# First full version of a hand-synchronised pre-norm layer: hyperbolic-distance causal attention with spike gating, then a dequantised SwiGLU feed-forward

A Trainium2 kernel in raw Bass, reviewed for correctness before it was run.

## The reference

~~~python
import numpy as np
import jax
import jax.numpy as jnp
def _softmax(x, axis=-1):
    return jax.nn.softmax(x, axis=axis)
def _gelu(x):
    return jax.nn.gelu(x, approximate=True)
def _silu(x):
    return jax.nn.silu(x)
def _sigmoid(x):
    return jax.nn.sigmoid(x)
def _layernorm(x, axis=-1, eps=1e-05):
    m = jnp.mean(x, axis=axis, keepdims=True)
    v = jnp.var(x, axis=axis, keepdims=True)
    return (x - m) / jnp.sqrt(v + eps)
def _scatter_add(tgt, idx, src, axis=0):
    return tgt.at[idx].add(src)
def _segment_sum(src, seg, n):
    return jax.ops.segment_sum(src, seg, n)
kernel_name = 'mk_seq_preln_d1_jaxref_r8_1b57e4'
def setup_inputs(seed: int=0):
    np.random.seed(seed)
    _w = jnp.asarray
    def _L0_attn_setup():
        import jax, jax.numpy as jnp
        import numpy as np
        B, T, C, H = (4, 128, 128, 16)
        D = C // H
        def _expmap0_split(u):
            mink = -u[..., :1] ** 2 + jnp.sum(u[..., 1:] ** 2, axis=-1, keepdims=True)
            nomin = jnp.sqrt(jnp.maximum(mink, 1e-08))
            time = jnp.cosh(nomin)
            space = jnp.sinh(nomin) * u[..., 1:] / nomin
            return (time, space)
        key = jax.random.key(seed)
        ks = jax.random.split(key, 6)
        s = 1.0 / np.sqrt(C)
        return {'x': jax.random.normal(ks[0], (B, T, C), jnp.float32), 'W_qkv': jax.random.normal(ks[1], (C, 3 * C), jnp.float32) * s, 'b_qkv': jnp.zeros((3 * C,), jnp.float32), 'W_out': jax.random.normal(ks[2], (C, C), jnp.float32) * s, 'b_out': jnp.zeros((C,), jnp.float32), 'w_sur': jax.random.normal(ks[3], (C,), jnp.float32) * s, 'b_sur': jnp.zeros((), jnp.float32), 'threshold': jnp.float32(0.5)}
    _L0_attn_in = _L0_attn_setup()
    def _L0_ffn_setup():
        import jax, jax.numpy as jnp
        import numpy as np
        DIM = 128
        HIDDEN = 384
        SCALE = 1.0 / 127.0
        def _dequant(w_int, dtype):
            return w_int.astype(dtype) * jnp.asarray(SCALE, dtype)
        key = jax.random.key(seed)
        k_x, k_g, k_u, k_d = jax.random.split(key, 4)
        x = jax.random.normal(k_x, (4, 256, DIM), dtype=jnp.float32)
        w_gate = jax.random.randint(k_g, (HIDDEN, DIM), -127, 128, dtype=jnp.int32)
        w_up = jax.random.randint(k_u, (HIDDEN, DIM), -127, 128, dtype=jnp.int32)
        w_down = jax.random.randint(k_d, (DIM, HIDDEN), -127, 128, dtype=jnp.int32)
        return {'x': x, 'w_gate': w_gate, 'w_up': w_up, 'w_down': w_down}
    _L0_ffn_in = _L0_ffn_setup()
    _d = {'L0_attn_x': _L0_attn_in['x'], 'L0_attn_W_qkv': _L0_attn_in['W_qkv'], 'L0_attn_b_qkv': _L0_attn_in['b_qkv'], 'L0_attn_W_out': _L0_attn_in['W_out'], 'L0_attn_b_out': _L0_attn_in['b_out'], 'L0_attn_w_sur': _L0_attn_in['w_sur'], 'L0_attn_b_sur': _L0_attn_in['b_sur'], 'L0_attn_threshold': _L0_attn_in['threshold'], 'L0_ffn_w_gate': _L0_ffn_in['w_gate'], 'L0_ffn_w_up': _L0_ffn_in['w_up'], 'L0_ffn_w_down': _L0_ffn_in['w_down']}
    _x0 = _d['L0_attn_x']
    _d['L0_attn_x'] = jax.random.normal(jax.random.fold_in(jax.random.key(seed), 1), (2, 1024, 128), dtype=_x0.dtype)
    del _x0
    return _d
def reference(L0_attn_x, L0_attn_W_qkv, L0_attn_b_qkv, L0_attn_W_out, L0_attn_b_out, L0_attn_w_sur, L0_attn_b_sur, L0_attn_threshold, L0_ffn_w_gate, L0_ffn_w_up, L0_ffn_w_down):
    def _L0_attn_ref(x, W_qkv, b_qkv, W_out, b_out, w_sur, b_sur, threshold):
        import jax, jax.numpy as jnp
        import numpy as np
        B, T, C, H = (4, 128, 128, 16)
        D = C // H
        def _expmap0_split(u):
            mink = -u[..., :1] ** 2 + jnp.sum(u[..., 1:] ** 2, axis=-1, keepdims=True)
            nomin = jnp.sqrt(jnp.maximum(mink, 1e-08))
            time = jnp.cosh(nomin)
            space = jnp.sinh(nomin) * u[..., 1:] / nomin
            return (time, space)
        Bx, Tx, Cx = x.shape
        importance = jax.nn.sigmoid(jnp.einsum('btc,c->bt', x, w_sur) + b_sur)
        spikes = (importance > threshold).astype(x.dtype)
        spike_mask = spikes[:, None, :, None]
        qkv = x @ W_qkv + b_qkv
        qkv = qkv.reshape(Bx, Tx, 3, H, D).transpose(2, 0, 3, 1, 4)
        q, k, v = (qkv[0], qkv[1], qkv[2])
        tq, sq = _expmap0_split(q)
        tk, sk = _expmap0_split(k)
        neg_inner = jnp.einsum('bhie,bhje->bhij', tq, tk) - jnp.einsum('bhid,bhjd->bhij', sq, sk)
        dist = jnp.arccosh(jnp.maximum(neg_inner, 1.0 + 1e-07))
        scores = -dist ** 2 / np.sqrt(D)
        causal = jnp.tril(jnp.ones((Tx, Tx), dtype=bool))
        scores = jnp.where(causal[None, None], scores, -jnp.inf)
        attn = jax.nn.softmax(scores, axis=-1) * spike_mask
        y = jnp.einsum('bhij,bhjd->bhid', attn, v)
        y = y.transpose(0, 2, 1, 3).reshape(Bx, Tx, Cx)
        return y @ W_out + b_out
    def _L0_ffn_ref(x, w_gate, w_up, w_down):
        import jax, jax.numpy as jnp
        import numpy as np
        DIM = 128
        HIDDEN = 384
        SCALE = 1.0 / 127.0
        def _dequant(w_int, dtype):
            return w_int.astype(dtype) * jnp.asarray(SCALE, dtype)
        wg = _dequant(w_gate, x.dtype)
        wu = _dequant(w_up, x.dtype)
        wd = _dequant(w_down, x.dtype)
        gate = jnp.einsum('bsd,hd->bsh', x, wg)
        up = jnp.einsum('bsd,hd->bsh', x, wu)
        h = jax.nn.silu(gate) * up
        return jnp.einsum('bsh,dh->bsd', h, wd)
    x = L0_attn_x
    x = x + _L0_attn_ref(_layernorm(x, axis=-1), L0_attn_W_qkv, L0_attn_b_qkv, L0_attn_W_out, L0_attn_b_out, L0_attn_w_sur, L0_attn_b_sur, L0_attn_threshold)
    x = x + _L0_ffn_ref(_layernorm(x, axis=-1), L0_ffn_w_gate, L0_ffn_w_up, L0_ffn_w_down)
    return x
_drawn_inputs = setup_inputs
def setup_inputs(seed=0):
    import zlib
    import numpy as np
    out = dict(_drawn_inputs(seed))
    spreads = {'L0_attn_b_qkv': (0.0, 0.1), 'L0_attn_b_out': (0.0, 0.1)}
    factors = {}
    for name, (base, spread) in spreads.items():
        noise = np.random.default_rng([zlib.crc32(name.encode()), seed]).standard_normal(out[name].shape)
        drawn = base * np.exp(spread * noise) if base else spread * noise
        out[name] = jnp.asarray(drawn.astype(out[name].dtype))
    for name, factor in factors.items():
        out[name] = (out[name] * factor).astype(out[name].dtype)
    return out
~~~

## The kernel

A first version; none has passed the check yet.

The kernel runs the whole layer in one block with explicit semaphores. It splits the lifted q and k into three bf16 parts so that scores come from one 64-row bf16 matmul. It masks by accumulating 1e35 on the diagonal block, and evaluates arccosh as twice a log of two square roots over a packed triangular buffer. Eight groups of four heads are software-pipelined: the next group's scores and clamps run under the current group's exponentials and value matmuls. The tail reuses the attention buffers for the output projection, second layer norm, gate/up, SiLU and down projection.

~~~python
import numpy as np
import concourse.bass as bass
from concourse import mybir
from contextlib import ExitStack
fp32 = mybir.dt.float32
bf16 = mybir.dt.bfloat16
i32 = mybir.dt.int32
ALU = mybir.AluOpType
ACT = mybir.ActivationFunctionType
AX = mybir.AxisListType
P = 128
B, T, C, H, HID = 2, 1024, 128, 16, 384
D = C // H
NT = T // P
TT = B * NT
U = 4
G = B * H // U
QUADS = H // U
BANK = 512
OFF = [t * (t + 1) // 2 * P for t in range(NT + 1)]
FU = OFF[NT]
FB = FU + NT
VW = D + 1
PARTS = 3
ROWS = 64
NTB, NPT = 2, 4
CH = [(c, jt) for c in range(2) for jt in range(4 * c + 4)]
NCH = len(CH)
EPS_LN = 1e-5
ONE_EPS = float(np.float32(1.0 + 1e-7))
MASKED = 1e35
SIGMA = 2.0 ** 0.5
NW = 3 * C + 1
HB = HID // P
COSH = [1 / 2, 1 / 24, 1 / 720, 1 / 40320, 1 / 3628800]
SINH = [1 / 6, 1 / 120, 1 / 5040, 1 / 362880, 1 / 39916800]
def layer(nc, x, w_qkv, b_qkv, w_out, b_out, w_sur, b_sur, threshold, w_gate, w_up, w_down, out):
    with ExitStack() as ctx:
        def sb(name, shape, dt=fp32):
            return ctx.enter_context(nc.sbuf_tensor(name, shape, dt))
        def sem(name):
            return ctx.enter_context(nc.semaphore(name))
        parts = nc.dram_tensor("qk_parts", [2, B * H, PARTS * D, T], bf16, kind="Internal").ap()
        Z = sb("Z", [P, U, FB])
        X = sb("X", [P, 2, FB])
        xres = sb("xres", [P, TT, C])
        Y = sb("Y", [P, TT, C])
        V9 = sb("V9", [P, G, NT * U * VW])
        Vg = sb("Vg", [P, NT, U, VW])
        PT = sb("PT", [P, NPT, BANK])
        Qs = sb("Qs", [P, 2, T], bf16)
        Ks = sb("Ks", [P, 2, T], bf16)
        Dg = sb("Dg", [P, 2, NT, P], bf16)
        yS = sb("yS", [P, T])
        W = sb("W", [P, NW])
        Wb = sb("Wb", [P, NW])
        Wo = sb("Wo", [P, C])
        bo = sb("bo", [P, C])
        thr = sb("thr", [P, 1])
        wint = sb("wint", [P, 3 * HB, P], i32)
        wT = sb("wT", [P, 3 * HB, P])
        ident = sb("ident", [P, P])
        identb = sb("identb", [P, P], bf16)
        nident = sb("nident", [P, P])
        onesb = sb("onesb", [P, P], bf16)
        maskb = sb("maskb", [P, P], bf16)
        epsln = sb("epsln", [P, 1])
        mhalf = sb("mhalf", [P, 1])
        phalf = sb("phalf", [P, 1])
        st6 = sb("st6", [P, TT, 6])
        mv = sb("mv", [P, TT, 2])
        sd = sb("sd", [P, TT])
        rstd = sb("rstd", [P, TT])
        sur = sb("sur", [P, TT])
        sg = sb("sg", [P, TT])
        spike = sb("spike", [P, G, NT])
        den = sb("den", [P, NT, U])
        PS = ctx.enter_context(nc.psum_tensor("PS", [P, 8, BANK], fp32))
        uq = X[:, 0, 0:TT * 2 * C].rearrange("p (t c) -> p t c", t=TT)
        usq = X[:, 1, 0:TT * 2 * C]
        wf = Y[:].rearrange("p t c -> p (t c)")[:, 0:3 * HB * P]
        xn = X[:, 1, 0:TT * C].rearrange("p (t c) -> p t c", t=TT)
        xnT = Z[:, 0, 0:TT * P]
        split = Z[:, 2:4, 0:PARTS * B * T // 2].bitcast(bf16).rearrange("p s (n t) -> p s n t", n=PARTS)
        small = [Z[:, 0, TT * P + 512 * i:TT * P + 512 * (i + 1)] for i in range(5)] + \
                [Z[:, 1, 512 * i:512 * (i + 1)] for i in range(9)]
        mk, mc, n0, rn, n2, ex, ei, ch, sh, co, p1, p2, cs, tmp = small
        msk = tmp.bitcast(i32)
        rem = PT
        x1 = Z[:, 0, 0:TT * C].rearrange("p (t c) -> p t c", t=TT)
        yT = Z[:, 1, 0:TT * P]
        xn2 = Z[:, 2, 0:TT * C].rearrange("p (t c) -> p t c", t=TT)
        xn2T = Z[:, 3, 0:TT * P]
        sil = X[:, 0, 0:2 * BANK].rearrange("p (n t) -> p n t", n=2)
        hT = X[:, 1, 0:2 * HB * BANK].rearrange("p (n a t) -> p n a t", n=2, a=HB)
        res = X[:, 0, 2 * BANK:4 * BANK].rearrange("p (n t c) -> p n t c", n=2, t=4)
        x_in = [sem(f"x_in{n}") for n in range(4)]
        w_in, wo_in, wi_in = sem("w_in"), sem("wo_in"), sem("wi_in")
        consts, wf_ready = sem("consts"), sem("wf_ready")
        dve_s, pool_s = sem("dve_s"), sem("pool_s")
        var_ready, sd_ready, xn_ready, tr_ready, tr_copied = (sem(n) for n in (
            "var_ready", "sd_ready", "xn_ready", "tr_ready", "tr_copied"))
        qkv_ready, qkv_used, usq_ready, mk_ready, root_ready, n2_ready, ex_ready, hat_ready = (sem(n) for n in (
            "qkv_ready", "qkv_used", "usq_ready", "mk_ready", "root_ready", "n2_ready", "ex_ready", "hat_ready"))
        sur_ready, sg_ready = sem("sur_ready"), sem("sg_ready")
        hatT_ready, h1_ready, r1_ready, h2_ready, h3_ready = (sem(n) for n in (
            "hatT_ready", "h1_ready", "r1_ready", "h2_ready", "h3_ready"))
        stored = sem("stored")
        stacks = [sem(f"stacks{u}") for u in range(U)]
        z_ready, z_used, roots_ready, sum_ready, log_ready, sq_ready, diag_ready, v_ready = (sem(n) for n in (
            "z_ready", "z_used", "roots_ready", "sum_ready", "log_ready", "sq_ready", "diag_ready", "v_ready"))
        t_ready, p_ready, pv_done, o_saved, yT_ready, den_step, y_norm = (sem(n) for n in (
            "t_ready", "p_ready", "pv_done", "o_saved", "yT_ready", "den_step", "y_norm"))
        e_yT, e_yTc, e_at, e_x1, e_var, e_sd, e_xn, e_xT, e_xTc, e_gu, e_sil, e_h, e_dn, e_res, e_out = (
            sem("e_" + n) for n in ("yT", "yTc", "at", "x1", "var", "sd", "xn", "xT", "xTc", "gu", "sil", "h",
                                    "dn", "res", "out"))
        block = ctx.enter_context(nc.Block())
        @block.sync
        def _(sp):
            xt = x.rearrange("b (t p) c -> p (b t) c", p=P)
            for n in range(4):
                sp.dma_start(xres[:, 4 * n:4 * n + 4, :], xt[:, 4 * n:4 * n + 4, :]).then_inc(x_in[n], 16)
            sp.dma_start(wint[:, 0:HB, :], w_gate.rearrange("(a p) d -> p a d", p=P)).then_inc(wi_in, 16)
            sp.dma_start(wint[:, HB:2 * HB, :], w_up.rearrange("(a p) d -> p a d", p=P)).then_inc(wi_in, 16)
            sp.dma_start(wint[:, 2 * HB:3 * HB, :], w_down.rearrange("d (a h) -> d a h", a=HB)).then_inc(wi_in, 16)
            for b in range(B):
                sp.wait_ge(h3_ready, 4 * (b + 1))
                for s in range(2):
                    for n in range(PARTS):
                        sp.dma_start(
                            parts[s, b * H:(b + 1) * H, n * D:(n + 1) * D, :],
                            split[:, s, n, b * T:(b + 1) * T]).then_inc(stored, 16)
            def load_stacks(n, u):
                r0, pr = ROWS * (u % 2), u // 2
                for first, reps, part in ((0, 3, 0), (24, 3, 1), (48, 2, 2)):
                    src = parts[0, bass.ds(n, 1), part * D:(part + 1) * D, :].rearrange("o d t -> (o d) t")
                    for rep in range(reps):
                        a = r0 + first + rep * D
                        sp.dma_start(Qs[a:a + D, pr, :], src).then_inc(stacks[u], 16)
                for first, rows in ((0, 24), (24, 24), (48, 16)):
                    src = parts[1, bass.ds(n, 1), 0:rows, :].rearrange("o d t -> (o d) t")
                    sp.dma_start(Ks[r0 + first:r0 + first + rows, pr, :], src).then_inc(stacks[u], 16)
            sp.wait_ge(stored, 16 * 2 * PARTS * B)
            for u in range(U):
                load_stacks(u, u)
            with sp.Fori(0, G - 1) as g:
                for u in range(U):
                    sp.wait_ge(z_ready, g * (U * NT) + (u + 1) * NT)
                    load_stacks(g * U + (U + u), u)
        NSTK = 11 * 16
        @block.gpsimd
        def _(pool):
            nc.gpsimd.memset(ident[:], 0.0).then_inc(pool_s, 1)
            nc.gpsimd.memset(maskb[:], 0.0).then_inc(pool_s, 1)
            nc.gpsimd.memset(V9[:], 1.0).then_inc(consts, 1)
            nc.gpsimd.memset(onesb[:], 1.0).then_inc(consts, 1)
            pool.wait_ge(pool_s, 2)
            nc.gpsimd.affine_select(out=ident[:], in_=ident[:], compare_op=ALU.not_equal, fill=1.0, base=0,
                                    pattern=[[-1, P]], channel_multiplier=1).then_inc(pool_s, 1)
            nc.gpsimd.affine_select(out=maskb[:], in_=maskb[:], compare_op=ALU.is_ge, fill=MASKED, base=0,
                                    pattern=[[-1, P]], channel_multiplier=1).then_inc(consts, 1)
            pool.wait_ge(pool_s, 3)
            nc.gpsimd.tensor_copy(identb[:], ident[:]).then_inc(consts, 1)
            nc.gpsimd.tensor_scalar(nident[:], ident[:], -1.0, 0.0, ALU.mult, ALU.add).then_inc(consts, 1)
            pool.wait_ge(wi_in, 48)
            nc.gpsimd.tensor_scalar(wf, wint[:].rearrange("p a d -> p (a d)"),
                                    float(np.float32(1.0 / 127.0)), 0.0, ALU.mult, ALU.add).then_inc(wf_ready, 1)
            with pool.Fori(0, G) as g:
                pool.wait_ge(pv_done, g * (U * NCH))
                pool.wait_ge(qkv_used, TT)
                nc.gpsimd.tensor_copy(Vg[:].rearrange("p t u w -> p (t u w)"),
                                      V9[:].rearrange("p g w -> p (g w)")[:, bass.ds(g * (NT * U * VW), NT * U * VW)]
                                      ).then_inc(v_ready, 1)
                for u in range(U):
                    pool.wait_ge(sq_ready, g * U + (u + 1))
                    pool.wait_ge(t_ready, g * (U * NCH) + NCH * max(u - 1, 0))
                    nc.gpsimd.tensor_tensor(
                        Dg[:, u % 2], nident[:].unsqueeze(1).to_broadcast([P, NT, P]),
                        Z[:, u, FU:FB].unsqueeze(2).to_broadcast([P, NT, P]), ALU.mult).then_inc(diag_ready, 1)
        @block.scalar
        def _(act):
            act.dma_start(W[:, 0:3 * C], w_qkv).then_inc(w_in, 16)
            act.dma_start(W[:, 3 * C:NW], w_sur.unsqueeze(1)).then_inc(w_in, 16)
            act.dma_start(Wb[:, 0:3 * C], b_qkv.partition_broadcast(P)).then_inc(w_in, 16)
            act.dma_start(Wb[:, 3 * C:NW], b_sur.partition_broadcast(P)).then_inc(w_in, 16)
            act.dma_start(thr[:], threshold.partition_broadcast(P)).then_inc(w_in, 16)
            act.dma_start(Wo[:], w_out).then_inc(wo_in, 16)
            act.dma_start(bo[:], b_out.partition_broadcast(P)).then_inc(wo_in, 16)
            act.wait_ge(var_ready, 1)
            nc.scalar.activation(sd[:], mv[:, :, 1], ACT.Sqrt, bias=epsln[:]).then_inc(sd_ready, 1)
            for n in range(4):
                act.wait_ge(tr_ready, n + 1)
                nc.scalar.copy(xnT[:, n * BANK:(n + 1) * BANK], PS[:, n % 2, :]).then_inc(tr_copied, 1)
            for n in range(3):
                act.wait_ge(tr_ready, n + 5)
                nc.scalar.copy(wT[:, HB * n:HB * (n + 1), :].rearrange("p a d -> p (a d)"),
                               PS[:, n % 2, 0:HID]).then_inc(tr_copied, 1)
            for b in range(B):
                act.wait_ge(qkv_used, NT * (b + 1))
                w = NT * 2 * C
                nc.scalar.activation(usq[:, b * w:(b + 1) * w],
                                     uq[:, b * NT:(b + 1) * NT, :].rearrange("p t c -> p (t c)"),
                                     ACT.Square).then_inc(usq_ready, 1)
            act.wait_ge(mk_ready, 1)
            nc.scalar.activation(n0, mk, ACT.Sqrt).then_inc(root_ready, 1)
            act.wait_ge(n2_ready, 1)
            nc.scalar.activation(ex, n2, ACT.Exp, scale=0.5).then_inc(ex_ready, 1)
            act.wait_ge(sur_ready, 1)
            nc.scalar.activation(sg[:], sur[:], ACT.Exp, scale=-1.0).then_inc(sg_ready, 1)
            for k in range(8):
                n, s = k // 2, k % 2
                act.wait_ge(hatT_ready, k + 1)
                nc.scalar.copy(split[:, s, 0, n * BANK:(n + 1) * BANK], PS[:, k % 4, :]).then_inc(h1_ready, 1)
                act.wait_ge(r1_ready, k + 1)
                nc.scalar.copy(split[:, s, 1, n * BANK:(n + 1) * BANK], rem[:, k % 2, :]).then_inc(h2_ready, 1)
            def log(g, u):
                act.wait_ge(sum_ready, g * U + (u + 1))
                nc.scalar.activation(Z[:, u, :], Z[:, u, :], ACT.Ln).then_inc(log_ready, 1)
            def exps(g, u):
                for k, (c, jt) in enumerate(CH):
                    n = u * NCH + k
                    w = BANK - max(jt - 4 * c, 0) * P
                    act.wait_ge(t_ready, g * (U * NCH) + (n + 1))
                    act.wait_ge(pv_done, g * (U * NCH) + max(n + 1 - NPT, 0))
                    nc.scalar.activation(PT[:, n % NPT, BANK - w:BANK], PS[:, 4 + n % NTB, BANK - w:BANK], ACT.Exp,
                                         scale=-SIGMA).then_inc(p_ready, 1)
            with act.Fori(0, G) as g:
                for u in range(U):
                    act.wait_ge(z_used, g * (U * NT) + (u + 1) * NT)
                    if u >= 2:
                        act.wait_ge(sum_ready, g * U + (u - 1))
                    nc.scalar.activation(X[:, u % 2, :], Z[:, u, :], ACT.Sqrt, scale=0.5, bias=mhalf[:])
                    nc.scalar.activation(Z[:, u, :], Z[:, u, :], ACT.Sqrt, scale=0.5, bias=phalf[:]
                                         ).then_inc(roots_ready, 1)
                log(g, 0)
                log(g, 1)
                log(g, 2)
                exps(g, 0)
                log(g, 3)
                exps(g, 1)
                exps(g, 2)
                exps(g, 3)
            for n in range(4):
                act.wait_ge(e_yT, n + 1)
                nc.scalar.copy(yT[:, n * BANK:(n + 1) * BANK], PS[:, n % 2, :]).then_inc(e_yTc, 1)
            act.wait_ge(e_var, 1)
            nc.scalar.activation(sd[:], mv[:, :, 1], ACT.Sqrt, bias=epsln[:]).then_inc(e_sd, 1)
            for n in range(4):
                act.wait_ge(e_xT, n + 1)
                nc.scalar.copy(xn2T[:, n * BANK:(n + 1) * BANK], PS[:, n % 2, :]).then_inc(e_xTc, 1)
                for a in range(HB):
                    k = n * HB + a
                    act.wait_ge(e_gu, k + 1)
                    if k >= 2:
                        act.wait_ge(e_h, k - 1)
                    nc.scalar.activation(sil[:, k % 2, :], PS[:, 2 + 2 * (k % 2), :], ACT.Silu).then_inc(e_sil, 1)
            ot = out.rearrange("b (t p) c -> p (b t) c", p=P)
            for n in range(4):
                act.wait_ge(e_res, n + 1)
                act.dma_start(ot[:, 4 * n:4 * n + 4, :], res[:, n % 2]).then_inc(e_out, 16)
            act.wait_ge(e_out, 64)
        @block.vector
        def _(dve):
            steps = [0]
            def step(ins):
                steps[0] += 1
                ins.then_inc(dve_s, 1)
                dve.wait_ge(dve_s, steps[0])
            nc.vector.memset(epsln[:], EPS_LN)
            nc.vector.memset(mhalf[:], -0.5)
            nc.vector.memset(phalf[:], 0.5)
            nc.vector.memset(PS[:, 6:8, :], 0.0)
            for t in range(TT):
                if t % 4 == 0:
                    dve.wait_ge(x_in[t // 4], 16)
                last = nc.vector.bn_stats(st6[:, t, :], xres[:, t, :])
            step(last)
            for t in range(TT):
                last = nc.vector.bn_aggr(mv[:, t, :], st6[:, t, :])
            last.then_inc(var_ready, 1)
            dve.wait_ge(sd_ready, 1)
            step(nc.vector.reciprocal(rstd[:], sd[:]))
            for t in range(TT):
                last = nc.vector.tensor_scalar(xn[:, t, :], xres[:, t, :], mv[:, t, 0:1], rstd[:, t:t + 1],
                                               ALU.subtract, ALU.mult).then_inc(xn_ready, 1)
            dve.wait_ge(w_in, 80)
            dve.wait_ge(consts, 2)
            v9 = V9[:].rearrange("p (b q) (t u w) -> p b q t u w", b=B, t=NT, u=U)
            for t in range(TT):
                pq = PS[:, 2 + t % 4, :]
                dve.wait_ge(qkv_ready, t + 1)
                nc.vector.tensor_tensor(uq[:, t, :], pq[:, 0:2 * C], Wb[:, 0:2 * C], ALU.add)
                nc.vector.tensor_tensor(v9[:, t // NT, :, t % NT, :, 0:D],
                                        pq[:, 2 * C:3 * C].rearrange("p (q u d) -> p q u d", q=QUADS, u=U),
                                        Wb[:, 2 * C:3 * C].rearrange("p (q u d) -> p q u d", q=QUADS, u=U), ALU.add)
                nc.vector.tensor_tensor(sur[:, t:t + 1], pq[:, 3 * C:NW], Wb[:, 3 * C:NW],
                                        ALU.add).then_inc(qkv_used, 1)
            dve.wait_ge(wo_in, 32)
            nc.vector.tensor_tensor(xres[:], xres[:], bo[:].unsqueeze(1).to_broadcast([P, TT, C]),
                                    ALU.add).then_inc(sur_ready, 1)
            us = usq.rearrange("p (m d) -> p m d", d=D)
            dve.wait_ge(usq_ready, 2)
            step(nc.vector.tensor_reduce(mk, us[:, :, 1:D], AX.X, ALU.add))
            step(nc.vector.tensor_tensor(mk, mk, us[:, :, 0], ALU.subtract))
            nc.vector.tensor_scalar(mk, mk, 1e-8, None, ALU.max).then_inc(mk_ready, 1)
            dve.wait_ge(mk_ready, 1)
            step(nc.vector.tensor_scalar(mc, mk, 1.0, None, ALU.min))
            for dst, cf in ((p1, COSH), (p2, SINH)):
                step(nc.vector.tensor_scalar(dst, mc, cf[-1], None, ALU.mult))
                for c in cf[-2::-1]:
                    step(nc.vector.scalar_tensor_tensor(dst, dst, c, mc, ALU.add, ALU.mult))
                step(nc.vector.tensor_scalar(dst, dst, 1.0, None, ALU.add))
            dve.wait_ge(root_ready, 1)
            step(nc.vector.reciprocal(rn, n0))
            step(nc.vector.tensor_tensor(rn, rn, mk, ALU.mult))
            nc.vector.tensor_tensor(n2, rn, n0, ALU.add).then_inc(n2_ready, 1)
            dve.wait_ge(n2_ready, 1)
            step(nc.vector.reciprocal(rn, n2))
            dve.wait_ge(ex_ready, 1)
            step(nc.vector.reciprocal(ei, ex))
            step(nc.vector.tensor_tensor(sh, ex, ei, ALU.subtract))
            step(nc.vector.tensor_tensor(co, sh, rn, ALU.mult))
            step(nc.vector.tensor_tensor(ch, ex, ei, ALU.add))
            step(nc.vector.tensor_scalar(cs, ch, 0.5, None, ALU.mult))
            step(nc.vector.tensor_scalar(msk, mk, 1.0, None, ALU.is_lt))
            step(nc.vector.copy_predicated(co, msk, p2))
            step(nc.vector.copy_predicated(cs, msk, p1))
            coq = co.rearrange("p (t s h) -> p t s h", t=TT, s=2)[:, :, 0, :]
            step(nc.vector.tensor_scalar(coq, coq, -1.0, None, ALU.mult))
            um = uq.rearrange("p t c -> p (t c)").rearrange("p (m d) -> p m d", d=D)
            for n in range(4):
                m = slice(128 * n, 128 * (n + 1))
                nc.vector.tensor_tensor(um[:, m, 1:D], um[:, m, 1:D],
                                        co[:, m].unsqueeze(2).to_broadcast([P, 128, D - 1]), ALU.mult)
                nc.vector.tensor_copy(um[:, m, 0], cs[:, m]).then_inc(hat_ready, 1)
            for k in range(8):
                n, s = k // 2, k % 2
                cols = slice(n * BANK, (n + 1) * BANK)
                dve.wait_ge(h1_ready, k + 1)
                nc.vector.tensor_tensor(rem[:, k % 2, :], PS[:, k % 4, :], split[:, s, 0, cols],
                                        ALU.subtract).then_inc(r1_ready, 1)
                dve.wait_ge(h2_ready, k + 1)
                dve.wait_ge(r1_ready, k + 1)
                nc.vector.tensor_tensor(split[:, s, 2, cols], rem[:, k % 2, :], split[:, s, 1, cols],
                                        ALU.subtract).then_inc(h3_ready, 1)
            dve.wait_ge(sg_ready, 1)
            step(nc.vector.tensor_scalar(sg[:], sg[:], 1.0, None, ALU.add))
            step(nc.vector.reciprocal(sg[:], sg[:]))
            for b in range(B):
                step(nc.vector.tensor_scalar(
                    spike[:, b * QUADS:(b + 1) * QUADS, :],
                    sg[:, b * NT:(b + 1) * NT].unsqueeze(1).to_broadcast([P, QUADS, NT]),
                    thr[:], None, ALU.is_gt))
            def clamp(g, u, t):
                w = (t + 1) * P
                bank = 2 * (t % 2)
                dve.wait_ge(z_ready, g * (U * NT) + (u * NT + t + 1))
                nc.vector.tensor_scalar(Z[:, u, OFF[t]:OFF[t] + w],
                                        PS[:, bank:bank + 2, :].rearrange("p b c -> p (b c)")[:, 0:w],
                                        ONE_EPS, None, ALU.max, ALU.min,
                                        accum_out=Z[:, u, FU + t:FU + t + 1]).then_inc(z_used, 1)
            def square(g, u, lo, hi):
                return nc.vector.tensor_tensor(Z[:, u, lo:hi], Z[:, u, lo:hi], Z[:, u, lo:hi], ALU.mult)
            def group(g, nxt):
                for u in range(U):
                    dve.wait_ge(roots_ready, g * U + (u + 1))
                    nc.vector.tensor_tensor(Z[:, u, :], Z[:, u, :], X[:, u % 2, :], ALU.add).then_inc(sum_ready, 1)
                for u in range(3):
                    dve.wait_ge(log_ready, g * U + (u + 1))
                    square(g, u, 0, FB).then_inc(sq_ready, 1)
                if nxt:
                    dve.wait_ge(t_ready, g * (U * NCH) + NCH)
                    clamp(g + 1, 0, 0)
                    clamp(g + 1, 0, 1)
                dve.wait_ge(log_ready, g * U + U)
                cut = [0, FB // 4, FB // 2, 3 * FB // 4, FB]
                for i in range(4):
                    last = square(g, 3, cut[i], cut[i + 1])
                    if i == 3:
                        last.then_inc(sq_ready, 1)
                    if nxt and i < 3:
                        clamp(g + 1, 0, 2 + 2 * i)
                        clamp(g + 1, 0, 3 + 2 * i)
                if nxt:
                    for u in (1, 2):
                        dve.wait_ge(t_ready, g * (U * NCH) + (u + 1) * NCH)
                        for t in range(NT):
                            clamp(g + 1, u, t)
                dve.wait_ge(pv_done, g * (U * NCH) + U * NCH)
                nc.vector.tensor_copy(yS[:], PS[:, 6:8, :].rearrange("p b c -> p (b c)")).then_inc(o_saved, 1)
                if nxt:
                    for t in range(NT):
                        clamp(g + 1, 3, t)
                yt = PS[:, 4:6, :].rearrange("p b c -> p (b c)").rearrange("p (t u r) -> p t u r", t=NT, u=U)
                dve.wait_ge(yT_ready, g + 1)
                nc.vector.reciprocal(den[:], yt[:, :, :, D]).then_inc(den_step, 1)
                dve.wait_ge(den_step, 2 * g + 1)
                nc.vector.tensor_tensor(
                    den[:], den[:],
                    spike[:].rearrange("p g t -> p (g t)")[:, bass.ds(g * NT, NT)].unsqueeze(2).to_broadcast([P, NT, U]),
                    ALU.mult).then_inc(den_step, 1)
                dve.wait_ge(den_step, 2 * g + 2)
                yg = Y[:].rearrange("p (b t) (q w) -> p b q t w", b=B, q=QUADS)
                nc.vector.tensor_tensor(
                    yg[:, bass.ds(g // QUADS, 1), bass.ds(g % QUADS, 1), :, :].rearrange(
                        "p b q t (u d) -> p (b q t) u d", u=U), yt[:, :, :, 0:D],
                    den[:].unsqueeze(3).to_broadcast([P, NT, U, D]), ALU.mult).then_inc(y_norm, 1)
            for u in range(U):
                for t in range(NT):
                    clamp(0, u, t)
            with dve.Fori(0, G - 1) as g:
                group(g, True)
            group(G - 1, False)
            for n in range(4):
                dve.wait_ge(e_at, n + 1)
                nc.vector.tensor_tensor(x1[:, 4 * n:4 * n + 4, :].rearrange("p t c -> p (t c)"), PS[:, 2 + n, :],
                                        xres[:, 4 * n:4 * n + 4, :].rearrange("p t c -> p (t c)"),
                                        ALU.add).then_inc(e_x1, 1)
            dve.wait_ge(e_x1, 4)
            for t in range(TT):
                last = nc.vector.bn_stats(st6[:, t, :], x1[:, t, :])
            step(last)
            for t in range(TT):
                last = nc.vector.bn_aggr(mv[:, t, :], st6[:, t, :])
            last.then_inc(e_var, 1)
            dve.wait_ge(e_sd, 1)
            step(nc.vector.reciprocal(rstd[:], sd[:]))
            for t in range(TT):
                nc.vector.tensor_scalar(xn2[:, t, :], x1[:, t, :], mv[:, t, 0:1], rstd[:, t:t + 1],
                                        ALU.subtract, ALU.mult).then_inc(e_xn, 1)
            def ffn_out(n):
                dve.wait_ge(e_dn, n + 1)
                if n >= 2:
                    dve.wait_ge(e_out, 16 * (n - 1))
                nc.vector.tensor_tensor(res[:, n % 2].rearrange("p t c -> p (t c)"), PS[:, 6 + n % 2, :],
                                        x1[:, 4 * n:4 * n + 4, :].rearrange("p t c -> p (t c)"),
                                        ALU.add).then_inc(e_res, 1)
            for n in range(4):
                for a in range(HB):
                    k = n * HB + a
                    dve.wait_ge(e_sil, k + 1)
                    if n >= 2 and a == 0:
                        dve.wait_ge(e_dn, n - 1)
                    nc.vector.tensor_tensor(hT[:, n % 2, a, :], sil[:, k % 2, :], PS[:, 3 + 2 * (k % 2), :],
                                            ALU.mult).then_inc(e_h, 1)
                if n >= 1:
                    ffn_out(n - 1)
            ffn_out(3)
        @block.tensor
        def _(pe):
            mm = nc.tensor.matmul
            def transposes(bank, srcs):
                for i, src in enumerate(srcs):
                    last = nc.tensor.transpose(PS[:, bank, i * P:(i + 1) * P], src, ident[:])
                return last
            pe.wait_ge(consts, 5)
            for n in range(4):
                pe.wait_ge(xn_ready, 4 * n + 4)
                if n >= 2:
                    pe.wait_ge(tr_copied, n - 1)
                transposes(n % 2, [xn[:, 4 * n + i, :] for i in range(4)]).then_inc(tr_ready, 1)
            pe.wait_ge(w_in, 80)
            for t in range(TT):
                pe.wait_ge(tr_copied, t // 4 + 1)
                if t >= 4:
                    pe.wait_ge(qkv_used, t - 3)
                mm(PS[:, 2 + t % 4, 0:NW], xnT[:, t * P:(t + 1) * P], W[:], start=True, stop=True
                   ).then_inc(qkv_ready, 1)
            pe.wait_ge(wf_ready, 1)
            for n in range(3):
                pe.wait_ge(tr_copied, n + 3)
                transposes(n % 2, [wf[:, (HB * n + a) * P:(HB * n + a + 1) * P] for a in range(HB)]
                           ).then_inc(tr_ready, 1)
            pe.wait_ge(tr_copied, 7)
            for k in range(8):
                n, s = k // 2, k % 2
                pe.wait_ge(hat_ready, n + 1)
                if k >= 4:
                    pe.wait_ge(r1_ready, k - 3)
                transposes(k % 4, [uq[:, 4 * n + i, s * C:(s + 1) * C] for i in range(4)]).then_inc(hatT_ready, 1)
            def scores(g, u, t, first=False):
                e, pr, bank = ROWS * (u % 2), u // 2, 2 * (t % 2)
                if t == 0:
                    pe.wait_ge(stacks[u], g * NSTK + NSTK)
                if not (first and u * NT + t < 2):
                    pe.wait_ge(z_used, g * (U * NT) + (u * NT + t - 1))
                lhs = Qs[e:e + ROWS, pr, t * P:(t + 1) * P]
                for c in range(t // 4 + 1):
                    w = min((t + 1) * P - c * BANK, BANK)
                    mm(PS[:, bank + c, 0:w], lhs, Ks[e:e + ROWS, pr, c * BANK:c * BANK + w], start=True, stop=True)
                d = (t % 4) * P
                mm(PS[:, bank + t // 4, d:d + P], identb[:], maskb[:], start=False, stop=True,
                   skip_group_check=True).then_inc(z_ready, 1)
            def transposed(g, n):
                u, (c, jt) = n // NCH, CH[n % NCH]
                bank = 4 + n % NTB
                if n % NCH == 0:
                    pe.wait_ge(sq_ready, g * U + (u + 1))
                if n >= NTB:
                    pe.wait_ge(p_ready, g * (U * NCH) + (n + 1 - NTB))
                t0 = max(jt, 4 * c)
                for t in range(t0, 4 * c + 4):
                    o = (t - 4 * c) * P
                    mm(PS[:, bank, o:o + P], Z[:, u, OFF[t] + jt * P:OFF[t] + (jt + 1) * P], ident[:],
                       is_transpose=True, start=(t == t0), stop=True, skip_group_check=True)
                if n % NCH == 0:
                    pe.wait_ge(diag_ready, g * U + (u + 1))
                o = (t0 - 4 * c) * P
                mm(PS[:, bank, o:BANK], onesb[:], Dg[:, u % 2, t0:4 * c + 4, :], start=False, stop=True,
                   skip_group_check=True).then_inc(t_ready, 1)
            def values(g, n):
                u, (c, jt) = n // NCH, CH[n % NCH]
                o = max(jt - 4 * c, 0) * P
                pe.wait_ge(p_ready, g * (U * NCH) + (n + 1))
                mm(PS[32 * u:32 * u + VW, 6 + c, o:BANK], Vg[:, jt, u, :], PT[:, n % NPT, o:BANK],
                   start=(jt == 0), stop=(jt == 4 * c + 3), skip_group_check=True).then_inc(pv_done, 1)
            def group(g, nxt):
                hooks = {}
                for v in range(3):
                    for t in range(NT):
                        hooks[NCH * (v + 1) + (0, 1, 3, 4, 6, 7, 9, 10)[t]] = (v, t)
                pe.wait_ge(y_norm, g)
                pe.wait_ge(v_ready, g + 1)
                for n in range(NTB):
                    transposed(g, n)
                for n in range(U * NCH):
                    if n + NTB < U * NCH:
                        transposed(g, n + NTB)
                    values(g, n)
                    if nxt and n in hooks:
                        scores(g + 1, *hooks[n])
                if nxt:
                    scores(g + 1, 3, 0)
                    scores(g + 1, 3, 1)
                pe.wait_ge(o_saved, g + 1)
                for t in range(NT):
                    last = nc.tensor.transpose(PS[:, 4 + t // 4, (t % 4) * P:(t % 4 + 1) * P],
                                               yS[:, t * P:(t + 1) * P], ident[:])
                last.then_inc(yT_ready, 1)
                if nxt:
                    for t in range(2, NT):
                        scores(g + 1, 3, t)
            for u in range(U):
                for t in range(NT):
                    scores(0, u, t, first=True)
            with pe.Fori(0, G - 1) as g:
                group(g, True)
            group(G - 1, False)
            pe.wait_ge(y_norm, G)
            for n in range(4):
                if n >= 2:
                    pe.wait_ge(e_yTc, n - 1)
                transposes(n % 2, [Y[:, 4 * n + i, :] for i in range(4)]
                           ).then_inc(e_yT, 1)
            for n in range(4):
                pe.wait_ge(e_yTc, n + 1)
                for i in range(4):
                    t = 4 * n + i
                    last = mm(PS[:, 2 + n, i * P:(i + 1) * P], yT[:, t * P:(t + 1) * P], Wo[:], start=True, stop=True)
                last.then_inc(e_at, 1)
            for n in range(4):
                pe.wait_ge(e_xn, 4 * n + 4)
                if n >= 2:
                    pe.wait_ge(e_xTc, n - 1)
                transposes(n % 2, [xn2[:, 4 * n + i, :] for i in range(4)]).then_inc(e_xT, 1)
            def down(n):
                pe.wait_ge(e_h, HB * (n + 1))
                if n >= 2:
                    pe.wait_ge(e_res, n - 1)
                for i in range(4):
                    for a in range(HB):
                        last = mm(PS[:, 6 + n % 2, i * P:(i + 1) * P], hT[:, n % 2, a, i * P:(i + 1) * P],
                                  wT[:, 2 * HB + a, :], start=(a == 0), stop=(a == HB - 1))
                last.then_inc(e_dn, 1)
            for n in range(4):
                pe.wait_ge(e_xTc, n + 1)
                for a in range(HB):
                    k = n * HB + a
                    if k >= 2:
                        pe.wait_ge(e_h, k - 1)
                    cols = slice(n * BANK, (n + 1) * BANK)
                    mm(PS[:, 2 + 2 * (k % 2), :], wT[:, a, :], xn2T[:, cols], start=True, stop=True)
                    mm(PS[:, 3 + 2 * (k % 2), :], wT[:, HB + a, :], xn2T[:, cols], start=True, stop=True
                       ).then_inc(e_gu, 1)
                if n >= 1:
                    down(n - 1)
            down(3)
_INS = ['L0_attn_x', 'L0_attn_W_qkv', 'L0_attn_b_qkv', 'L0_attn_W_out', 'L0_attn_b_out', 'L0_attn_w_sur',
        'L0_attn_b_sur', 'L0_attn_threshold', 'L0_ffn_w_gate', 'L0_ffn_w_up', 'L0_ffn_w_down']
def kernel(**inputs):
    import numpy as _np
    import concourse.bacc as _bacc
    from concourse import mybir as _mybir
    from concourse.bass_utils import run_bass_kernel_spmd as _run
    nc = _bacc.Bacc("TRN2", target_bir_lowering=False, num_devices=1)
    arrays, args = {}, []
    for name in _INS:
        a = _np.ascontiguousarray(inputs[name])
        if a.ndim == 0:
            a = a.reshape(1)
        arrays[f"in_{name}"] = a
        args.append(nc.dram_tensor(f"in_{name}", a.shape, _mybir.dt.from_np(a.dtype), kind="ExternalInput").ap())
    args.append(nc.dram_tensor("out_0", (B, T, C), _mybir.dt.float32, kind="ExternalOutput").ap())
    layer(nc, *args)
    r = _run(nc, [arrays], core_ids=[0])
    return r.results[0]["out_0"]
~~~

## The check

The check is the build for the chip, then a run in the instruction-level simulator with its race detector on. The run must end, and the outputs must be finite and agree with the reference within bounds. The ways it can end:

A. it passes
B. a data race: two accesses to the same memory (SBUF, PSUM or DRAM) that nothing orders, a PSUM bank conflict among them
C. a semaphore race: a wait that different increments can meet, or an increment or clear that is not ordered with a wait and can change what the wait sees
D. deadlock or hang: instructions wait on each other for ever, whether the build finds the cycle, the simulator stops, or the run times out
E. NaN or inf turns up in an output or on the way
F. wrong values: finite, but they differ from the reference by more than the check allows
G. a read of memory that was never written or still holds another tile's data, or an access out of bounds
H. the build refuses the kernel: no space, an operand or instruction that the hardware rules do not allow, or a check of the builder such as low-precision accumulation
I. the chip stops the program with an error

## The review, before the run

**Space.** `Z` takes about 74 KB per partition, `X` 37 KB, and the total is near 179 KB, which fits. About 66 semaphores are used. All eight PSUM banks are held by `PS`.

**Prologue, safe.**
- `usq` overlays `xn`. ACT has already waited `tr_ready` up to 7, so the transposes have read `xn`.
- Bank reuse in the `wf` transposes (`tr_copied, n + 3`) and the hat transposes (`r1_ready, k - 3`) counts correctly.
- `stored` reaches 2·3·2·16 = 192, and SP waits for all of it before reading `parts`.
- Each stack gets 11 DMAs, matching `NSTK`. A reload follows `z_ready` for that head, so increments of two trips never mix.

**Main loop, safe.**
- Score banks alternate by `t % 2`, and `z_used` at i-1 frees the bank of score i-2.
- Clamps for g+1 overwrite `Z[:, u]` only after `t_ready` reaches g·48+(u+1)·12. That count also covers Pool's read, because PE waited `diag_ready`.
- PT slots: exp n waits for `pv_done` n-3. Dg slots: u waits for the `t_ready` of u-2.
- `hooks` ends at n = 46. `scores(g+1,0,2)` at n = 15 needs `clamp(g+1,0,0)`, which needs `t_ready` 12, already issued. `log(g,3)` needs only exps of head 0. No cycle appears here.
- `y_norm` and `o_saved` protect banks 4–5 and 6–7. The initial `memset(PS[:, 6:8, :], 0.0)` makes the unwritten rows of each quadrant readable.
- Written bits: per "PSUM — Partial Sum Buffer" in the Trainium skill, a start clears a bank by quadrant. The four heads' accumulators sit in separate quadrants. The later fp32 transposes overwrite cleared columns, and the ones matmul then adds.

**Numerics.** 4/√8 = √2 matches `SIGMA`. Masked logs are near 40.6, so their exponentials vanish. The clamp keeps 0.5z-0.5 positive. The bf16 row shift cancels in the normalisation.

**Tail: the least trusted place.** PE issues all four second-norm transposes in one loop, before any gate/up matmul:

`if n >= 2: pe.wait_ge(e_xTc, n - 1)`

So n = 2 needs one copy and n = 3 needs two. ACT does not make its four copies together. Inside its `for n` loop it copies tile n, then runs `for a in range(HB)` with `act.wait_ge(e_gu, k + 1)`.

The trace is:
1. PE transposes n = 0 and n = 1. ACT copies n = 0, so `e_xTc` = 1.
2. PE transposes n = 2. ACT goes on to k = 0 and waits for `e_gu` ≥ 1.
3. PE reaches n = 3 and waits for `e_xTc` ≥ 2.
4. The second `e_xTc` increment is ACT's copy of n = 1, which lies behind three waits on `e_gu`.
5. The first `e_gu` increment is in PE's later loop, behind its n = 3 transpose.

No other instruction increments either semaphore. `e_xTc` stays at 1 and `e_gu` at 0. DVE then waits on `e_sil`, so the program cannot end. The earlier `yT` phase has the same PE wait shape, but ACT copies all four tiles in an uninterrupted loop, so it is sound.

**A second fault further on.** ACT issues the output DMAs after its FFN loop, all on `e_out`. DVE's `dve.wait_ge(e_out, 16 * (n - 1))` at n = 2 wants DMA 0 complete, but DMA 1 can be in flight and contribute to the 16. "DMA: Bandwidth & Descriptors" in the Trainium skill warns of this sharing. The run stops before reaching it.

**What could fail earlier.**
- The store to `parts` pairs a [16, 8, 1024] destination with a [128, 1024] source, which the builder may dislike.
- `g // QUADS` and `g % QUADS` on a loop value, and `accum_out` with a `min`, rely on builder support.
- On ACT, the in-place root follows another read of `Z` without a wait. That is a same-engine write after read, in queue order.

Chances: A 1%, B 5%, C 3%, D 79%, E 1%, F 2%, G 1%, H 7%, I 1%.

Forecast: D

## The result

The version deadlocked.

~~~text
DeadlockException: Deadlock detected!
simulate(): machine quiescent with 46 timeline(s) still parked — deadlock:
  core 0 I-1354: parked on SemWait { wait: SyncWait { sync_type: semaphore, id: 161, ant_name: Some("e_sil"), wait_mode: sem_ge_imm, wait_value: Some(1), wait_reg: None }, receive_overhead_ns: 7 }
  core 0 I-1356: parked on DeviceAcquire { device: Engine { engine: DVE, component: WAIT_STAGE }, role: OTHER, parts: DeviceParts { mask: 65535, mode: 0 } }
  core 0 I-1358: parked on DeviceAcquire { device: Engine { engine: DVE, component: WAIT_STAGE }, role: OTHER, parts: DeviceParts { mask: 65535, mode: 0 } }
  core 0 I-1360: parked on DeviceAcquire { device: Engine { engine: DVE, component: WAIT_STAGE }, role: OTHER, parts: DeviceParts { mask: 65535, mode: 0 } }
  core 0 I-1362: parked on DeviceAcquire { device: Engine { engine: DVE, component: WAIT_STAGE }, role: OTHER, parts: DeviceParts { mask: 65535, mode: 0 } }
  core 0 I-1364: parked on DeviceAcquire { device: Engine { engine: DVE, component: WAIT_STAGE }, role: OTHER, parts: DeviceParts { mask: 65535, mode: 0 } }
  core 0 I-1366: parked on DeviceAcquire { device: Engine { engine: DVE, component: WAIT_STAGE }, role: OTHER, parts: DeviceParts { mask: 65535, mode: 0 } }
  core 0 I-1368: parked on DeviceAcquire { device: Engine { engine: DVE, component: WAIT_STAGE }, role: OTHER, parts: DeviceParts { mask: 65535, mode: 0 } }
  core 0 I-2695: parked on DeviceAcquire { device: Engine { engine: PE, component: WAIT_STAGE }, role: OTHER, parts: DeviceParts { mask: 65535, mode: 0 } }
  core 0 I-2695: parked on SemWait { wait: SyncWait { sync_type: semaphore, id: 159, ant_name: Some("e_xTc"), wait_mode: sem_ge_imm, wait_value: Some(2), wait_reg: None }, receive_overhead_ns: 29 }
  core 0 I-2696: parked on DeviceAcquire { device: Engine { engine: PE, component: WAIT_STAGE }, role: OTHER, parts: DeviceParts { mask: 65535, mode: 0 } }
  core 0 I-2697: parked on DeviceAcquire { device: Engine { engine: PE, component: WAIT_STAGE }, role: OTHER, parts: DeviceParts { mask: 65535, mode: 0 } }
  core 0 I-2698: parked on DeviceAcquire { device: Engine { engine: PE, component: WAIT_STAGE }, role: OTHER, parts: DeviceParts { mask: 65535, mode: 0 } }
  core 0 I-2700: parked on DeviceAcquire { device: Engine { engine: PE, component: WAIT_STAGE }, role: OTHER, parts: DeviceParts { mask: 65535, mode: 0 } }
  core 0 I-2701: parked on DeviceAcquire { device: Engine { engine: PE, component: WAIT_STAGE }, role: OTHER, parts: DeviceParts { mask: 65535, mode: 0 } }
[cut]
~~~

## The repair

A later version passed the same check. Against the failing version:

~~~diff
--- before.py
+++ after.py
@@ -26,6 +26,7 @@
 NTB, NPT = 2, 4
 CH = [(c, jt) for c in range(2) for jt in range(4 * c + 4)]
 NCH = len(CH)
+NSTK = 11 * 16
 EPS_LN = 1e-5
 ONE_EPS = float(np.float32(1.0 + 1e-7))
 MASKED = 1e35
@@ -93,7 +94,7 @@
         xn2T = Z[:, 3, 0:TT * P]
         sil = X[:, 0, 0:2 * BANK].rearrange("p (n t) -> p n t", n=2)
         hT = X[:, 1, 0:2 * HB * BANK].rearrange("p (n a t) -> p n a t", n=2, a=HB)
-        res = X[:, 0, 2 * BANK:4 * BANK].rearrange("p (n t c) -> p n t c", n=2, t=4)
+        res = X[:, 0, 2 * BANK:6 * BANK].rearrange("p (n t c) -> p n t c", n=4, t=4)
         x_in = [sem(f"x_in{n}") for n in range(4)]
         w_in, wo_in, wi_in = sem("w_in"), sem("wo_in"), sem("wi_in")
         consts, wf_ready = sem("consts"), sem("wf_ready")
@@ -147,7 +148,11 @@
                 for u in range(U):
                     sp.wait_ge(z_ready, g * (U * NT) + (u + 1) * NT)
                     load_stacks(g * U + (U + u), u)
-        NSTK = 11 * 16
+            ot = out.rearrange("b (t p) c -> p (b t) c", p=P)
+            for n in range(4):
+                sp.wait_ge(e_res, n + 1)
+                sp.dma_start(ot[:, 4 * n:4 * n + 4, :], res[:, n]).then_inc(e_out, 16)
+            sp.wait_ge(e_out, 64)
         @block.gpsimd
         def _(pool):
             nc.gpsimd.memset(ident[:], 0.0).then_inc(pool_s, 1)
@@ -248,17 +253,11 @@
             for n in range(4):
                 act.wait_ge(e_xT, n + 1)
                 nc.scalar.copy(xn2T[:, n * BANK:(n + 1) * BANK], PS[:, n % 2, :]).then_inc(e_xTc, 1)
-                for a in range(HB):
-                    k = n * HB + a
-                    act.wait_ge(e_gu, k + 1)
-                    if k >= 2:
-                        act.wait_ge(e_h, k - 1)
-                    nc.scalar.activation(sil[:, k % 2, :], PS[:, 2 + 2 * (k % 2), :], ACT.Silu).then_inc(e_sil, 1)
-            ot = out.rearrange("b (t p) c -> p (b t) c", p=P)
-            for n in range(4):
-                act.wait_ge(e_res, n + 1)
-                act.dma_start(ot[:, 4 * n:4 * n + 4, :], res[:, n % 2]).then_inc(e_out, 16)
-            act.wait_ge(e_out, 64)
+            for k in range(4 * HB):
+                act.wait_ge(e_gu, k + 1)
+                if k >= 2:
+                    act.wait_ge(e_h, k - 1)
+                nc.scalar.activation(sil[:, k % 2, :], PS[:, 2 + 2 * (k % 2), :], ACT.Silu).then_inc(e_sil, 1)
         @block.vector
         def _(dve):
             steps = [0]
@@ -430,9 +429,7 @@
                                         ALU.subtract, ALU.mult).then_inc(e_xn, 1)
             def ffn_out(n):
                 dve.wait_ge(e_dn, n + 1)
-                if n >= 2:
-                    dve.wait_ge(e_out, 16 * (n - 1))
-                nc.vector.tensor_tensor(res[:, n % 2].rearrange("p t c -> p (t c)"), PS[:, 6 + n % 2, :],
+                nc.vector.tensor_tensor(res[:, n].rearrange("p t c -> p (t c)"), PS[:, 6 + n % 2, :],
                                         x1[:, 4 * n:4 * n + 4, :].rearrange("p t c -> p (t c)"),
                                         ALU.add).then_inc(e_res, 1)
             for n in range(4):
~~~

## Which parts matter

Each of these was run through the same check:

- only the part of the repair at lines 433 to 435 (from `if n >= 2:`) of the failing version: was refused by the build ("IndexError: index 2 for dimension 1 is out of range [0, 2) for [128, 2, 4, 128]. Note bass does not support negative indexing. /   line 602, in kernel: layer(nc, *args) /   line 262, in layer: @block.vector")
- the repair without its part at lines 96 to 96 (from `res = X[:, 0, 2 * BANK:4 * BANK].rearrange("p (n t c) -> p n t c", n=2`) of the failing version: was refused by the build ("IndexError: index 2 for dimension 1 is out of range [0, 2) for [128, 2, 4, 128]. Note bass does not support negative indexing. /   line 601, in kernel: layer(nc, *args) /   line 119, in layer: @block.sync")
- the repair without its part at lines 150 to 150 (from `NSTK = 11 * 16`) of the failing version: produced NaN or inf ("output 0 (2, 1024, 128): relative error nan (under 2e-2 is asked for); farthest at (0, 0, 0): nan for -109.41979217529297; 262144 of 262144 elements are not finite")
- the repair without its part at lines 433 to 435 (from `if n >= 2:`) of the failing version: failed with a semaphore race ("SemaphoreRace: DVE (I-1385) waits for semaphore $165 e_out >= 16, which can be met by SP (I-258) (incremented it to 16) and also by SP (I-260) (incremented it to 32): on hardware the wait may pass after either.")
- only the part of the repair at lines 29 to 29 (from `EPS_LN = 1e-5`) of the failing version: deadlocked, as before
- only the part of the repair at lines 96 to 96 (from `res = X[:, 0, 2 * BANK:4 * BANK].rearrange("p (n t c) -> p n t c", n=2`) of the failing version: deadlocked, as before

## Why

The fault is a cycle between PE and ACT in the second layer norm and feed-forward.

In PE code order, the second-norm transposes form one loop over `n`, guarded by `if n >= 2:` and `pe.wait_ge(e_xTc, n - 1)`. The gate/up loop, whose last matmul carries `.then_inc(e_gu, 1)`, comes after that whole loop.

In ACT code order, one loop over `n` copies a tile with `.then_inc(e_xTc, 1)`. It then runs `for a in range(HB)`, which begins with `act.wait_ge(e_gu, k + 1)`. The copy of tile 1 therefore comes after three waits on `e_gu`.

The order of events is:
1. PE transposes tiles 0 and 1 with no wait on `e_xTc`.
2. ACT copies tile 0, so `e_xTc` is 1. ACT moves to k = 0 and waits for `e_gu` >= 1.
3. PE passes its wait for 1 at n = 2, transposes tile 2, and waits at n = 3 for `e_xTc` >= 2.
4. The second `e_xTc` increment lies behind ACT's wait. The first `e_gu` increment lies behind PE's wait. Nothing else increments either semaphore.

The tool's lines agree. PE's I-2695 is parked on `e_xTc` with `wait_value: Some(2)`, and DVE's I-1354 is parked on `e_sil` with `wait_value: Some(1)`, so no SiLU had completed.

The gate/up loop also waits for 2, at n = 1. PE cannot have been there: at k = 2 it waits for `e_h` >= 1, and `e_h` needs a SiLU first. ACT's own parked wait is not among the lines shown of the message; the code supplies it.

The cure is the ACT hunk that ends the copy loop after `.then_inc(e_xTc, 1)` and starts a separate `for k in range(4 * HB):`. The loop of four copies then waits only on `e_xT`, PE leaves its transposes, and `e_gu` rises. This removes the cycle rather than hiding it. No run applied that hunk alone, and none applied the rest of the repair without it. It rests on the trace, on the complete repair passing, and on the `NSTK` line alone and the `res` line alone both deadlocking as before.

The rest of the repair concerns the output path.
- Dropping DVE's `dve.wait_ge(e_out, 16 * (n - 1))` cures a second fault, hidden behind the deadlock. With the rest of the repair in place but this wait and the `res[:, n % 2]` after it kept, the check reports a semaphore race on `e_out` >= 16: two output DMAs can meet it.
- Four `res` slots make that wait unnecessary. The DVE edit's `res[:, n]` and SP's need those slots: without the slots the build gives the `IndexError`. With the slots but without the DVE edit, the result is the semaphore race above.
- The ACT hunk also deletes ACT's output DMAs, so SP's new ones must accompany it. Without that part all 262144 elements are not finite, since nothing writes `out`.
- Moving `NSTK` to module level has nothing to do with the fault.

Whether the output DMAs could have stayed on ACT, with the loop split, four `res` slots and no DVE wait, is not run. Splitting the loop and changing nothing else is also not run; by the race shown above it would be expected to meet the `e_out` fault next.

## On a chip

Yes. Both engines run their own instruction streams and neither wait can be met, so the chip would hang too; "Debugging Trainium Hangs" in the Trainium skill lists unsatisfiable semaphore waits among the causes of kernel hangs. This rests on that page and the code's order; no chip run is shown.

## The review in hindsight

The review was right. The deciding step was to place the second `e_xTc` increment in ACT's order, "behind three waits on `e_gu`", and the first `e_gu` increment in PE's order, behind the n = 3 transpose. The tool then showed PE waiting for exactly 2 on `e_xTc` and DVE waiting on `e_sil`, as the trace said.

Comparing with the `yT` phase was also useful. The PE guard has the same shape there, and the uninterrupted ACT copy loop makes it sound, so the guard by itself was not the fault.

The second fault it named, DVE's wait on the shared `e_out`, was borne out by the run of the repair without lines 433 to 435. In that run the DMAs come from SP instead of ACT, but the shared count is the same.

The worries about the builder (the store to `parts`, the indices `g // QUADS` and `g % QUADS`, and `accum_out`) were closed by the passing version, which keeps those lines.

## What to carry to other kernels

When one engine runs a stage for all tiles before the next stage, and its partner interleaves the two stages per tile, count how many tiles the first may run ahead. Here two PSUM banks allowed two tiles plus one release, and the fourth tile needed a copy that sat behind the later stage. For each wait, find the exact increment that meets it and read every wait that stands before that increment on its engine. A deadlock can hide a later fault, so keep checking beyond it: several DMAs in flight on one semaphore cannot identify which of them has finished.
